# A change to a kernel

A Trainium2 kernel in raw Bass. Each change is traced through the code before it is run; then its result is given, and at the end why.

## The inputs

From the reference program:

~~~python
kernel_name = 'mk_recurrent_d1_jaxref_r4_9e49bf'
~~~

The reference program's inputs, by name, type and shape:

~~~text
L0_attn_hidden_states: float32 [4, 512, 512]
L0_attn_slope_rate: float32 [16, 1, 1]
L0_attn_w_qkv: float32 [6144, 512]
L0_attn_w_gate: float32 [2048, 512]
L0_attn_w_out: float32 [512, 2048]
L0_attn_norm_w: float32 [2048]
L0_ffn_router_weight: float32 [64, 512]
L0_ffn_router_bias: float32 [64]
L0_ffn_expert_bias: float32 [64, 512]
~~~

## The kernel

This version passes the check below. Parts that the changes do not touch are left out, as marked.

~~~python
from contextlib import ExitStack
import concourse.bass as bass
from concourse import mybir
F32 = mybir.dt.float32
F32R = mybir.dt.float32r
ALU = mybir.AluOpType
ACT = mybir.ActivationFunctionType
AX = mybir.AxisListType
NB = 4
T = 512
H = 512
NH = 16
HD = 128
NE = 64
C = 128
NPAIR = NH // 2
CYC = 2 * NPAIR
SLOTS = 28
# ... lines 19 to 31 stand in the diff
        def pb(name):
            return ctx.enter_context(nc.psum_tensor(name, [128, 512], F32))
        def sem(name):
            return ctx.enter_context(nc.semaphore(name))
        dxh = nc.dram_tensor("dxh", (128, 14, T), F32, kind="Internal").ap()
        dxl = nc.dram_tensor("dxl", (128, 14, T), F32, kind="Internal").ap()
        dgd = nc.dram_tensor("dgd", (NB, T, H), F32, kind="Internal").ap()
        XH = sb("XH", [128, 14, T], F32R)
        XL = sb("XL", [128, 14, T], F32R)
# ... lines 41 to 43 left out
        ST = sb("ST", [128, 1024])
        OH = sb("OH", [128, 1024], F32R)
        OL = sb("OL", [128, 1024], F32R)
        Y = sb("Y", [128, 2, 4, H])
        Q = sb("Q", [128, 2, T])
        K = sb("K", [128, 2, T])
        G = sb("G", [128, 2, 2, T])
        VT = sb("VT", [128, 2, 2, T])
        V = sb("V", [128, 2, 4, C])
        P = sb("P", [128, 2, T])
        KD = sb("KD", [128, 3 * C])
        KV = sb("KV", [128, 3, C])
        SQ = sb("SQ", [128, T])
        GH = sb("GH", [128, 2, 2, T], F32R)
        GL = sb("GL", [128, 2, 2, T], F32R)
        SS = sb("SS", [128, 2, T])
# ... lines 60 to 66 stand in the diff
        WT = sb("WT", [128, 2, T], F32R)
        M8 = sb("M8", [128, 4, 8])
        SC = sb("SC", [128, 4, NE])
        mx = sb("mx", [128, 4])
        zs = sb("zs", [128, 4])
        rz = sb("rz", [128, 4])
        sw = sb("sw", [128, 2, 4])
        ident = sb("ident", [128, 128])
# ... lines 75 to 82 stand in the diff
        ve = sb("ve", [128, 2, 2])
        rs = sb("rs", [128, 2, 4, 2])
        nb = sb("nb", [128, 4])
        sv = sb("sv", [128, 4])
        rr = sb("rr", [128, 2, 4])
        BA = pb("BA")
        BS = [pb("BS0"), pb("BS1")]
        BD = pb("BD")
        PS = pb("PS")
        PT = pb("PT")
        PO = pb("PO")
        PX = pb("PX")
# ... lines 95 to 98 left out
        def dsem(name):
            s = sem(name)
            count[s.name] = 0
            return s
        s_x = [dsem(f"s_x{i}") for i in range(NXT)]
        s_xb = [dsem(f"s_xb{i}") for i in range(7)]
        s_us = dsem("s_us")
        s_gl = [dsem(f"s_gl{i}") for i in range(NXT)]
        s_gs = [dsem(f"s_gs{i}") for i in range(NXT)]
        s_tx = [dsem(f"s_tx{i}") for i in range(8)]
        s_tg = [dsem(f"s_tg{i}") for i in range(8)]
# ... lines 110 to 119 stand in the diff
            prog[e].append(f)
        def op(e, f):
            s = done[e]
            count[s.name] += 1
            prog[e].append(lambda eng: f(eng).then_inc(s, 1))
            return s, count[s.name]
        def dma(s, f):
            count[s.name] += 16
            prog["sp"].append(lambda eng: f(eng).then_inc(s, 16))
            return s, count[s.name]
        def wait(e, *tokens):
            for t in tokens:
                if t and t[1] > waited[e].get(t[0].name, 0):
                    waited[e][t[0].name] = t[1]
                    prog[e].append(lambda eng, t=t: eng.wait_ge(t[0], t[1]))
        def f32(ap):
            return ap.bitcast(F32)
        def mm3(eng, o, ah, al, bh, bl_, first, last, skip=False):
# ... lines 138 to 151 stand in the diff
                    e.matmul(b[:, :], zero[:, 0:128], zero, start=True, stop=True)
                for _ in range(WARM):
                    i = e.matmul(PX[:, 0:128], zero[:, 0:128], zero[:, 0:128], start=True, stop=True)
                return i
            tk["warm"] = op("pe", pe)
            op("pool", lambda e: e.memset(half_[:, :], -0.5))
            a = op("pool", lambda e: e.memset(ident[:, :], 0.0))
            wait("pool", a)
# ... lines 160 to 165 stand in the diff
            op("pool", lambda e: e.tensor_scalar(ixq[:, 0:C], ixq[:, 0:C], 0.0, None, ALU.min))
            op("pool", lambda e: e.iota(ixq[:, C:2 * C], [[-1, C]], base=-1, channel_multiplier=0,
                                        allow_small_or_imprecise_dtypes=True))
            op("pool", lambda e: e.memset(ones[:, :], 1.0))
# ... lines 170 to 191 stand in the diff
            tk["rw"] = dma(s_rw, lambda e: e.dma_start(RW, rw))
            for k in range(2):
                tk["eb"] = dma(s_eb, lambda e, k=k: e.dma_start(EB[k * NE:(k + 1) * NE, :], eb))
        def router_parts():
            wait("dve", tk["rw"], tk["eb"])
# ... lines 197 to 199 left out
            op("dve", lambda e: e.tensor_tensor(RX[:, :, 1, :], RW, f32(RX[:, :, 0, :]), ALU.subtract))
            tk["router"] = op("dve", lambda e: e.tensor_tensor(EL[:, :], EB[:, :], f32(EH[:, :]), ALU.subtract))
        xr_free = [None] * NXT
        xr_next = [0]
        def x_tile(b, t, *more):
            k = xr_next[0] % NXT
            xr_next[0] += 1
            wait("sp", xr_free[k], *more)
            return XR[:, k, :], dma(s_x[k], lambda e: e.dma_start(XR[:, k, :], x[b, t * 128:(t + 1) * 128, :])), k
        def x_stats(h, t, tiles):
            wait("dve", tk.get("rs"))
# ... lines 211 to 224 left out
        def x_norm(h, t, tiles):
# ... lines 226 to 231 left out
            n1 = op("act", lambda e: e.activation(a1, a1, ACT.Identity, bias=nb[:, t:t + 1],
                                                  scale=rs[:, h, t, 1:2]))
            tk["xn", h, t] = (n0, n1)
        def first_stats(b, ts, tiles):
            u = ts[0] // 2
            made = []
            for i, t in enumerate(ts):
                wait("dve", tiles[t][1])
                made.append(op("dve", lambda e, i=i, t=t: e.bn_stats(st6[:, 2 * u + i, :], tiles[t][0])))
            for i, t in enumerate(ts):
                wait("dve", made[i])
                a = op("dve", lambda e, i=i, t=t: e.bn_aggr(mv[:, 0, t, b, :], st6[:, 2 * u + i, :]))
            wait("dve", a, tk.get(("ve_read", u)))
            s = slice(ts[0], ts[1] + 1)
            a = op("dve", lambda e: e.tensor_scalar(ve[:, u, :], mv[:, 0, s, b, 1], LN_EPS, None, ALU.add))
            wait("pool", a, tk["half"])
            tk["rs"] = tk["ve_read", u] = a = op("pool", lambda e: e.tensor_tensor(
                rs[:, 0, s, b], ve[:, u, :], half_[:, 0:2], ALU.pow))
            for t in ts:
                tk["rs", 0, t, b] = a
# ... lines 252 to 254 left out
        def first_norm1(ts, tiles):
            s = slice(ts[0], ts[1] + 1)
            wait("dve", tk["rs", 0, ts[0], 1])
            a = op("dve", lambda e: e.scalar_tensor_tensor(nb[:, s], mv[:, 0, s, 1, 0], -1.0, rs[:, 0, s, 1],
                                                           ALU.mult, ALU.mult))
            wait("act", a, tk["rs", 0, ts[0], 1])
            for t in ts:
                ap, tok, k = tiles[t]
                wait("act", tok)
                tk["n1", t] = op("act", lambda e, t=t, ap=ap: e.activation(
                    ap, ap, ACT.Identity, bias=nb[:, t:t + 1], scale=rs[:, 0, t, 1:2]))
        def first_turn(tile, bank, *tokens):
            wait("pe", tk["ident"], *tokens)
            def pe(e):
                for kt in range(4):
                    m = e.transpose(bank[:, kt * 128:(kt + 1) * 128], tile[0][:, kt * 128:(kt + 1) * 128], ident[:, :])
                return m
            d = op("pe", pe)
            if tile[2] is not None:
                xr_free[tile[2]] = d
            return d
        def first_a(t, bank, d):
            s = slice(t * 128, (t + 1) * 128)
            a = bank[:, :].rearrange("p (k n) -> p k n", k=4)
            wait("act", d)
            ha = op("act", lambda e: e.activation(XH[:, 0:4, s], a, ACT.Copy))
            tk["ca", t] = op("act", lambda e: e.activation(
# ... lines 282 to 329 stand in the diff
        stg_free = [None, None, None]
        def w_load(n):
            c, k = divmod(n, 5)
            wait("sp", *(stg_free[n % 3] or ()))
            tk["stg", n] = dma(s_stg[n % 3], lambda e: e.dma_start(
                STG[:, n % 3, :], wp[c % NPAIR, kind(4 * c + k) if k < 4 else k]))
        def w_sums(g):
            c, k = divmod(g, 4)
            n = 5 * c + k
            src = STG[:, n % 3, :]
            a11, a12, a21, a22 = (src[:, i * 256:(i + 1) * 256] for i in range(4))
            s1, s2, s3, s4 = (ST[:, i * 256:(i + 1) * 256] for i in range(4))
            wait("pool", tk["stg", n], tk.get("st_h"), tk.get("st_l"))
            a = op("pool", lambda e: e.tensor_tensor(s1, a21, a22, ALU.add))
            op("pool", lambda e: e.tensor_tensor(s3, a11, a21, ALU.subtract))
            wait("pool", a)
            a = op("pool", lambda e: e.tensor_tensor(s2, s1, a11, ALU.subtract))
            tk["s3", g] = a
            wait("pool", a)
            tk["s4", g] = op("pool", lambda e: e.tensor_tensor(s4, a12, s2, ALU.subtract))
        W_PARTS = [(0, 2, "stg", 0, 2), (2, 5, "s3", 0, 3), (5, 6, "s4", 3, 4), (6, 7, "stg", 3, 4)]
        def w_parts(g, which):
# ... lines 352 to 354 left out
            for i in which:
                b0, b1, of, s0, s1 = W_PARTS[i]
# ... lines 357 to 374 left out
        def o_parts(c):
            n = 5 * c + 4
            src = STG[:, n % 3, :]
            wait("act", tk["stg", n], tk.get(("y", c - 1, 0, 3)), tk.get(("y", c - 1, 1, 3)))
# ... lines 379 to 384 left out
        def product(g, q):
# ... lines 386 to 388 left out
            wb, xb = PROD[q]
            chain = BS[g % 2]
            bank = BA if q in (1, 2) else BD if q in (5, 3) else chain
            first = q in (1, 5)
            wait("pe", tk["w", g, wb])
            if h:
                wait("pe", tk["xb", xb])
            else:
                wait("pe", *first_tokens(xb))
            if q == 1:
                wait("pe", tk.get("ba_free"))
            elif q == 5:
                wait("pe", *tk.get("bd_free", ()))
# ... lines 402 to 409 left out
            def pe(e):
                for kt in range(2):
                    w = slice(wb * 256 + kt * 128, wb * 256 + (kt + 1) * 128)
                    i = mm3(e, bank[:, :], WH[:, u, w], WL[:, u, w], XH[:, 2 * xb + kt, :], XL[:, 2 * xb + kt, :],
                            first and kt == 0, q in (2, 3, 4) and kt == 1, True)
                return i
# ... lines 416 to 418 left out
            if q == 1:
                wait("act", d, tk.get(("bs_free", g % 2)))
# ... lines 421 to 464 left out
        def evict(g, o, b, bank, tok):
            c, k = g // 4, kind(g)
            dst = place(g, o, b)
            func = ACT.Sigmoid if k == GG else ACT.Silu
            src = dst if bank is None else bank[:, :]
            wait("act", tok)
            if bank is not None:
                wait("act", *[t for t in place_free(g, o, b) if t])
            a = op("act", lambda e: e.activation(dst, src, func))
            if k == GV:
                tk["vt", c, o, b] = a
            elif k == GG:
                tk["g", c, o, b] = a
# ... lines 478 to 485 stand in the diff
                for t in range(4):
                    m = e.transpose(PT[:, chunk(t)], VT[:, r, b, chunk(t)], ident[:, :])
                return m
            d = op("pe", pe)
            tk["vt_read", r, b] = d
            wait("act", d, tk.get(("v_read", b)), *tk.pop(("v_first", b), ()))
            a = op("act", lambda e: e.activation(V[:, b, :, :], PT[:, :].rearrange("p (t n) -> p t n", t=4), ACT.Copy))
            tk["v", c, r, b] = a
            tk["pt"] = (a,)
        def scores(c, r, b):
            h = 2 * (c % NPAIR) + r
            q, kk = q_at(c, r, b), k_at(c, r, b)
            wait("pe", tk["q", c, r, b], tk["k", c, r, b], *tk.get("ps", ()))
            def pe(e):
                for k in range(4):
                    m = e.matmul(PS[:, chunk(k)], kk[:, chunk(k)], q[:, chunk(k)], start=True, stop=True)
                return m
# ... lines 503 to 509 stand in the diff
            tk["ps"] = (tk["p", b],)
        def k_turn(c, r, b):
            h = 2 * (c % NPAIR) + r
            kk = k_at(c, r, b)
            wait("pe", tk["k", c, r, b], tk["ident"], *tk.get("pt", ()))
            def pe(e):
                for i in range(3):
                    m = e.transpose(PT[:, chunk(i)], kk[:, chunk(i)], ident[:, :])
                return m
            d = op("pe", pe)
            tk["turned", b] = d
            tk["k_read", b] = (d, tk.get(("score", b)))
            wait("act", d, tk["ke"], tk.get("state"))
            tk["kd"] = op("act", lambda e: e.activation(KD[:, :], PT[:, 0:3 * C], ACT.Copy, scale=KE[:, h:h + 1]))
        def states(c, r, b):
            h = 2 * (c % NPAIR) + r
            wait("pe", tk["kd"], tk["v", c, r, b])
            def pe(e):
                for i in range(3):
                    m = e.matmul(PT[:, chunk(i)], KD[:, chunk(i)], V[:, b, i, :], start=True, stop=True)
# ... lines 530 to 536 stand in the diff
                a = op("dve", lambda e, i=i: e.scalar_tensor_tensor(KV[:, i, :], KV[:, i - 1, :], past,
                                                                    PT[:, chunk(i)], ALU.mult, ALU.add))
            tk["kv"] = a
            tk["pt"] = (a,)
        def inter(c, r, b):
            h = 2 * (c % NPAIR) + r
            q = q_at(c, r, b)
            wait("pe", tk["kv"], *tk.get("po", ()))
            def pe(e):
                for k in (1, 2, 3):
                    m = e.matmul(PO[:, chunk(k)], KV[:, k - 1, :], q[:, chunk(k)], start=(k == 1), stop=False,
                                 skip_group_check=True)
                return m
# ... lines 550 to 557 left out
            def pe(e):
                for k in range(4):
                    m = e.matmul(PO[:, chunk(k)], V[:, b, k, :], P[:, b, chunk(k)], start=False, stop=True,
                                 skip_group_check=True)
                return m
# ... lines 563 to 569 left out
        def squares(c, r, b):
            wait("act", tk["out", c, r, b], tk.get("sq_read"))
# ... lines 572 to 574 left out
            if c % NPAIR == 0 and r == 0:
                wait("pool", tk.get(("rms", b)))
                a = op("pool", lambda e: e.tensor_copy(SS[:, b, :], SQ[:, :]))
            else:
                wait("pool", tk["ss", b])
                a = op("pool", lambda e: e.tensor_tensor(SS[:, b, :], SS[:, b, :], SQ[:, :], ALU.add))
            tk["ss", b] = tk["sq_read"] = a
        def gate(c, r, b):
# ... lines 583 to 586 left out
            wait("dve", tk["kept", r, b] if late else tk["out", c, r, b], tk["g", c, r, b], tk["nw"])
            tk["gf", r, b] = op("dve", lambda e: e.scalar_tensor_tensor(gf, o, NW[:, h:h + 1], gf,
                                                                        ALU.mult, ALU.mult))
        def gate_high(c, r, b):
# ... lines 591 to 593 left out
            wait("act", tk.get(("y", c - 1, b, 3)))
# ... lines 595 to 603 left out
        def ypart(c, b, t, bank=None):
            bank, free = bank or (PX, tk.get("px", ()))
            wait("pe", tk["gl", 0, b], tk["gl", 1, b], tk["o", c], *free)
            def pe(e):
                s = slice(t * 128, (t + 1) * 128)
                for r in range(2):
                    o = slice(r * 512, (r + 1) * 512)
                    i = mm3(e, bank[:, :], GH[:, r, b, s], GL[:, r, b, s], OH[:, o], OL[:, o], r == 0, r == 1)
                return i
# ... lines 613 to 615 left out
            if c % NPAIR == 0:
                wait("dve", tk.get(("y_read", b, t)))
# ... lines 618 to 622 left out
            if bank is PX:
                tk["px"] = (a,)
        L = LG[:, 0:4 * NE].rearrange("p (t e) -> p t e", t=4)
# ... lines 626 to 628 left out
            return a
        def ffn_logits(h, b):
            wait("pe", tk["router"], *tk.get("px", ()))
            if h:
# ... lines 633 to 641 stand in the diff
                    e.matmul(PX[:, :], w, XH[:, i, :], start=(n == 0), stop=False)
                    m = e.matmul(PX[:, :], w, XL[:, i, :], start=False, stop=(n == len(terms) - 1))
                return m
            d = op("pe", pe)
            wait("act", d, tk["rb"], tk.get("lg_read"), tk["router"])
            tk["lg"] = op("act", lambda e: e.activation(LG[:, :], PX[:, :], ACT.Identity, bias=RB[:, 0:1]))
            tk["px"] = (tk["lg"],)
        def ffn_exp(b):
            wait("pe", tk["lg"], *tk.get("px", ()))
            def pe(e):
                for t in range(4):
                    m = e.transpose(PX[:, t * 128:(t + 1) * 128], LG[:, t * 128:(t + 1) * 128], ident[:, :])
                return m
# ... lines 655 to 664 left out
        def ffn_scores(b):
# ... lines 666 to 676 left out
        def ffn_weights(b):
            wait("dve", tk["l"], tk.get(("sw_read", b)))
# ... lines 679 to 683 left out
        def ffn_turn(b):
            wait("pe", tk["wx"], *tk.get("px", ()))
            def pe(e):
                for t in range(4):
                    s = slice(t * 128, (t + 1) * 128)
                    m = e.transpose(PX[:, s], LG[:, s], ident[:, :])
                return m
            d = op("pe", pe)
            tk["lg_read"] = d
            wait("act", d, tk.get(("wt_read", b)))
# ... lines 694 to 697 left out
        def rms_in(b, bank, free=None):
            wait("pe", tk["ss", b], *(tk["ps"] if free is None else free))
            def pe(e):
                for t in range(4):
                    m = e.matmul(bank[:, t * 4:(t + 1) * 4], SS[:, b, t * 128:(t + 1) * 128], ones[:, :],
                                 start=True, stop=True)
                return m
# ... lines 705 to 707 left out
            wait("dve", d, tk.get("rr_made"))
# ... lines 709 to 711 left out
            wait("pool", a, *[tk.get(("y_read", b, t)) for t in range(4)])
# ... lines 713 to 719 left out
        def g_make(h, b, t):
            (ap, tok, k), kg = g_tiles.pop((h, b, t))
            dst = XR[:, kg, :]
            wait("dve", tok, xr_free[kg])
            n = normed(h, t, b, dst, ap)
            xr_free[k] = n
            wait("pe", tk["wt", b], *tk.get("px", ()))
            w = WT[:, b, t * 128:(t + 1) * 128]
            def pe(e):
                e.matmul(PX[:, :], w, EH[:, :], start=True, stop=False)
                return e.matmul(PX[:, :], w, EL[:, :], start=False, stop=True)
# ... lines 731 to 741 left out
        def g_load(h, b, t, ap, s, *free):
            wait("sp", tk["gd", h, b, t], *free)
            return dma(s, lambda e: e.dma_start(ap, dgd[2 * h + b, t * 128:(t + 1) * 128, :]))
        def final(h, b, t, xt, gt, s, en="pool"):
# ... lines 746 to 750 left out
            wait(en, a, xtok)
# ... lines 752 to 754 left out
        U = XR[:, 2:4, :].rearrange("p a n -> p (a n)")[:, 0:7 * C].rearrange("p (k n) -> p k n", k=7)
# ... lines 756 to 764 left out
        def unit_turn(t, kk):
            tiles = tile_of[1, t]
            wait("pe", tk["ident"], *tk["xn", 1, t], *tk.get("px", ()))
            def pe(e):
                for i, (b, kt) in enumerate(((0, kk), (0, kk + 2), (1, kk + 2), (1, kk))):
                    m = e.transpose(PX[:, chunk(i)], tiles[b][0][:, chunk(kt)], ident[:, :])
                return m
            d = op("pe", pe)
            if kk:
                for ap, tok, k in tiles:
                    xr_free[k] = d
            wait("act", d, xr_free[2], xr_free[3])
# ... lines 777 to 793 stand in the diff
            a = op("dve", lambda e: e.tensor_tensor(U.bitcast(F32R), U, f32(UH), ALU.subtract))
            s = slice(t * 128, (t + 1) * 128)
            wait("sp", tk["uh"], a)
            dma(s_us, lambda e: e.dma_start(dxh[:, kk::2, s], f32(UH)))
            d = dma(s_us, lambda e: e.dma_start(dxl[:, kk::2, s], U))
            xr_free[2] = xr_free[3] = tk["uh_free"] = tk["us"] = d
        def x_block(i, free):
            s = slice(2 * i, 2 * i + 2)
            wait("sp", tk["us"], free)
            dma(s_xb[i], lambda e: e.dma_start(f32(XH[:, s, :]), dxh[:, s, :]))
            tk["xb", i] = dma(s_xb[i], lambda e: e.dma_start(f32(XL[:, s, :]), dxl[:, s, :]))
        at = {}
        def plan(s, f, *a):
            at.setdefault(s, []).append((f, a))
# ... lines 808 to 815 left out
        def heads_of(c, base):
            steps = (k_turn, scores, states, inter, intra, gate, gate_high, gate_low)
            for r, s in ((0, base + 7), (1, base + 21)):
                for b, o in ((0, (7, 7, 9, 11, 13, 13, 14, 15)), (1, (11, 10, 13, 15, 17, 17, 18, 19))):
                    for f, k in zip(steps, o):
# ... lines 821 to 827 stand in the diff
            for s, f, r, b in ((9, v_turn, 0, 0), (11, v_turn, 0, 1), (20, v_turn, 1, 0), (24, v_turn, 1, 1),
                               (14, k_turn, 0, 0), (14, scores, 0, 0), (15, states, 0, 0), (17, inter, 0, 0),
                               (19, intra, 0, 0), (19, save, 0, 0),
                               (17, scores, 0, 1), (18, k_turn, 0, 1), (19, states, 0, 1), (21, inter, 0, 1),
                               (23, intra, 0, 1), (23, save, 0, 1),
                               (21, k_turn, 1, 0), (21, scores, 1, 0), (22, states, 1, 0), (25, inter, 1, 0),
                               (26, intra, 1, 0), (26, save, 1, 0),
                               (24, k_turn, 1, 1), (24, scores, 1, 1), (26, states, 1, 1), (28, inter, 1, 1),
                               (30, intra, 1, 1), (30, save, 1, 1),
                               (24, gate, 0, 0), (25, gate_high, 0, 0), (26, gate_low, 0, 0), (27, gate_all, 1, 0),
                               (28, gate_all, 0, 1), (30, gate_all, 1, 1)):
                plan(base + s, f, c, r, b)
        tile_of = {}
        def load_tiles(h, t):
# ... lines 842 to 881 stand in the diff
            k = xr_next[0] % NXT
            xr_next[0] += 1
            fin[b, t] = (*xt, XR[:, k, :], g_load(0, b, t, XR[:, k, :], s_gl[k], xr_free[k]), k)
        def final_first(b, t):
            xa, xtok, k, ga, gtok, kg = fin[b, t]
            xr_free[kg], xr_free[k] = final(0, b, t, (xa, xtok), (ga, gtok), s_out[k])
        base = SLOTS * NPAIR
# ... lines 889 to 960 stand in the diff
            h = c // NPAIR
            last = g + 1 == 4 * CYC
            for i, (n, q) in enumerate(((g, 6), (g, 5), (g, 2), (g, 7), (g + 1, 1), (g, 4), (g, 3))):
                if (n == g or not last) and ("prod", n, q) not in tk:
                    product(n, q)
# ... lines 966 to 970 left out
        base = SLOTS * (CYC - 1)
# ... lines 972 to 979 left out
        def tail_load(i, b, t, sx, sg):
            (xa, xf), (ga, gf) = sx, sg
            wait("sp", *xf)
            xt = dma(s_tx[i], lambda e: e.dma_start(xa, x[2 + b, t * 128:(t + 1) * 128, :]))
# ... lines 984 to 1011 left out
        with nc.Block() as block:
            @block.tensor
            def _(eng):
# ... lines 1015 to 1017 left out
            def _(eng):
# ... lines 1019 to 1021 left out
            def _(eng):
# ... lines 1023 to 1025 left out
            def _(eng):
# ... lines 1027 to 1029 left out
            def _(eng):
                for f in prog["sp"]:
                    f(eng)
def layout(a):
# ... lines 1034 to 1036 left out
    rb = np.asarray(a["L0_ffn_router_bias"])
    qkv, gate, wo = (np.asarray(a[f"L0_attn_w_{n}"]) for n in ("qkv", "gate", "out"))
    heads = qkv.reshape(NH, 3, HD, H)
    wp = np.empty((NPAIR, 5, 128, 1024), qkv.dtype)
    for p in range(NPAIR):
        h0, h1 = 2 * p, 2 * p + 1
        wp[p, 0] = np.concatenate([tiles(heads[h0, 2]), tiles(heads[h1, 2])], 1)
        wp[p, 1] = np.concatenate([tiles(heads[h0, 0]), tiles(heads[h0, 1])], 1)
        wp[p, 2] = np.concatenate([tiles(gate[h * HD:(h + 1) * HD]) for h in (h0, h1)], 1)
        wp[p, 3] = np.concatenate([tiles(heads[h1, 0]), tiles(heads[h1, 1])], 1)
        wp[p, 4] = np.concatenate([wo[:, h * HD:(h + 1) * HD].T for h in (h0, h1)], 1)
# ... lines 1048 to 1057 stand in the diff
    import numpy as np
    import concourse.bacc as bacc
    from concourse.bass_utils import run_bass_kernel_spmd
    nc = bacc.Bacc("TRN2", target_bir_lowering=False, num_devices=1, dynamic_dma_scratch_size=1024)
    arrays, args = {}, []
    for name, a in layout(inputs).items():
        arrays[f"in_{name}"] = a = np.ascontiguousarray(a)
        args.append(nc.dram_tensor(f"in_{name}", a.shape, mybir.dt.from_np(a.dtype), kind="ExternalInput").ap())
    out = nc.dram_tensor("out_0", (NB, T, H), F32, kind="ExternalOutput").ap()
    build(nc, *args, out)
    r = run_bass_kernel_spmd(nc, [arrays], core_ids=[0])
    return r.results[0]["out_0"]
~~~

## The check

Each version is built for the chip and then run in the instruction-level simulator with its race detector on. The run must end, and the outputs must be finite and agree with the reference within bounds. A version can fail by a data race, a semaphore race, a deadlock, NaN or inf, wrong values, a read of memory that it has not written, or a refusal by the build. The simulator fills memory that was never written with NaN and refuses most reads of bytes that still belong to an earlier tile.

## Change 1, to the kernel above

~~~diff
--- before.py
+++ after.py
@@ -19,13 +19,14 @@
 DQW = 2 * C
 LN_EPS = 1e-5
 RMS_EPS = 1e-6
-WARM = 16
+WARM = 8
+EARLY = 6
 NXT = 4
-X11, X21, X22, XT1, XT2, XT3, XT4 = range(7)
+X11, X21, X22, XT3, XT1, XT2, XT4 = range(7)
 A11, A12, AS1, AS2, AS3, AS4, A22 = range(7)
 PROD = {1: (A11, X11), 2: (A12, X21), 3: (AS4, X22), 4: (A22, XT4), 5: (AS1, XT1), 6: (AS2, XT2), 7: (AS3, XT3)}
 GV, GQ0, GG, GQ1 = range(4)
-def build(nc, x, wp, nw, slope, rw, rb, eb, out):
+def build(nc, x, wp, small, rw, eb, out):
     with ExitStack() as ctx:
         def sb(name, shape, dt=F32):
             return ctx.enter_context(nc.sbuf_tensor(name, shape, dt))
@@ -60,7 +61,6 @@
         DQ = sb("DQ", [128, NH, DQW])
         XR = sb("XR", [128, NXT, H])
         RX = sb("RX", [128, 4, 2, NE], F32R)
-        RB = sb("RB", [128, 1])
         EH = sb("EH", [128, H], F32R)
         EL = sb("EL", [128, H], F32R)
         LG = sb("LG", [128, T])
@@ -75,8 +75,8 @@
         ones = sb("ones", [128, 4])
         half_ = sb("half_", [128, 4])
         ik = sb("ik", [128, 1])
-        NW = sb("NW", [128, NH])
-        SL = sb("SL", [128, NH])
+        SMALL = sb("SMALL", [128, 2 * NH + 1])
+        SL, NW, RB = SMALL[:, 0:NH], SMALL[:, NH:2 * NH], SMALL[:, 2 * NH:2 * NH + 1]
         KE = sb("KE", [128, NH])
         st6 = sb("st6", [128, 4, 6])
         mv = sb("mv", [128, 2, 4, 2, 2])
@@ -110,10 +110,8 @@
         s_to = [dsem(f"s_to{i}") for i in range(8)]
         s_xs = [dsem(f"s_xs{i}") for i in range(4)]
         s_stg = [dsem(f"s_stg{i}") for i in range(3)]
-        s_sl = dsem("s_sl")
-        s_nw = dsem("s_nw")
+        s_sm = dsem("s_sm")
         s_rw = dsem("s_rw")
-        s_rb = dsem("s_rb")
         s_eb = dsem("s_eb")
         s_out = [dsem(f"s_out{i}") for i in range(NXT)]
         def raw(e, f):
@@ -138,14 +136,17 @@
             eng.matmul(o, ah, bh, start=first, stop=False, skip_group_check=skip)
             eng.matmul(o, ah, bl_, start=False, stop=False, skip_group_check=skip)
             return eng.matmul(o, al, bh, start=False, stop=last, skip_group_check=skip)
+        def chunk(k):
+            return slice(k * C, (k + 1) * C)
         zero = P[:, 1, :]
-        ixq = P[:, 0, 0:DQW]
+        ixq = DQ[:, NH - 1, :]
+        neg = KD[:, 0:128]
         tk = {}
         def constants():
             tk["zero"] = op("dve", lambda e: e.memset(zero, 0.0))
             a = op("dve", lambda e: e.memset(sv[:, :], 0.0))
             wait("act", a)
-            op("act", lambda e: e.activation(sv[:, :], sv[:, :], ACT.Exp))
+            tk["sv"] = op("act", lambda e: e.activation(sv[:, :], sv[:, :], ACT.Exp))
             wait("pe", tk["zero"])
             def pe(e):
                 for b in BS:
@@ -160,6 +161,11 @@
             tk["ident"] = op("pool", lambda e: e.affine_select(
                 out=ident[:, :], in_=ident[:, :], compare_op=ALU.not_equal, fill=1.0, base=0,
                 pattern=[[-1, 128]], channel_multiplier=1))
+            a = op("pool", lambda e: e.memset(neg, 0.0))
+            wait("pool", a)
+            tk["neg"] = op("pool", lambda e: e.affine_select(
+                out=neg, in_=neg, compare_op=ALU.not_equal, fill=-1.0, base=0,
+                pattern=[[-1, 128]], channel_multiplier=1))
             a = op("pool", lambda e: e.iota(ixq[:, 0:C], [[-1, C]], base=0, channel_multiplier=1,
                                             allow_small_or_imprecise_dtypes=True))
             wait("pool", a)
@@ -170,22 +176,32 @@
             tk["ix"] = op("pool", lambda e: e.iota(ik[:, :], [[0, 1]], base=1 - C, channel_multiplier=1,
                                                    allow_small_or_imprecise_dtypes=True))
             tk["half"] = tk["ix"]
-        def decays():
+        def decays(lo, hi):
             wait("act", tk["sl"], tk["ix"])
-            for h in range(NH):
+            for h in range(lo, hi):
                 a = op("act", lambda e, h=h: e.activation(DQ[:, h, :], ixq, ACT.Exp, scale=SL[:, h:h + 1]))
-                tk["decay", h // 4] = a
-            tk["ixq"] = a
-            tk["ke"] = op("act", lambda e: e.activation(KE[:, :], SL[:, :], ACT.Exp, scale=ik[:, 0:1]))
-        def decays_masked(g):
-            hs = slice(4 * g, 4 * g + 4)
-            wait("pool", tk["decay", g])
-            tk["dq", g] = op("pool", lambda e: e.affine_select(
+                tk["decay", h] = a
+        def decays_masked(lo, hi):
+            hs = slice(lo, hi)
+            wait("pool", tk["decay", hi - 1])
+            a = op("pool", lambda e: e.affine_select(
                 out=DQ[:, hs, 0:C], in_=DQ[:, hs, 0:C], compare_op=ALU.is_ge, fill=0.0, base=0,
-                pattern=[[0, 4], [1, C]], channel_multiplier=-1))
-        def small_loads():
-            tk["nw"] = dma(s_nw, lambda e: e.dma_start(NW[:, :], nw))
-            tk["rb"] = dma(s_rb, lambda e: e.dma_start(RB[:, :], rb))
+                pattern=[[0, hi - lo], [1, C]], channel_multiplier=-1))
+            for h in range(lo, hi):
+                tk["dq", h] = a
+        def end_decays():
+            tk["ke"] = op("act", lambda e: e.activation(KE[:, :], SL, ACT.Exp, scale=ik[:, 0:1]))
+            wait("act", tk["sv"])
+            op("act", lambda e: e.activation(sv[:, :], sv[:, :], ACT.Silu))
+        def keep_warm(*tokens):
+            wait("pe", *tokens)
+            def pe(e):
+                for _ in range(WARM):
+                    i = e.matmul(BD[:, 0:128], zero[:, 0:128], zero[:, 0:128], start=True, stop=True)
+                return i
+            op("pe", pe)
+        def small_load():
+            tk["sl"] = tk["nw"] = tk["rb"] = dma(s_sm, lambda e: e.dma_start(SMALL[:, :], small))
         RW = LG[:, 0:4 * NE].rearrange("p (a e) -> p a e", a=4)
         EB = SQ
         def router_loads():
@@ -282,48 +298,55 @@
                 Y[:, 0, t, :].rearrange("p (k n) -> p k n", k=4), a, ACT.Copy))
             wait("dve", tk["ca", t])
             tk["xa", 0, t] = op("dve", lambda e: e.tensor_tensor(XL[:, 0:4, s], a, f32(XH[:, 0:4, s]), ALU.subtract))
-        mixes = tuple(a.rearrange("p (k n) -> p k n", k=8) for a in (
-            K[:, :, :].rearrange("p a n -> p (a n)"), V[:, :, :, :].rearrange("p a k n -> p (a k n)"),
-            Y[:, 1, 0:2, :].rearrange("p a n -> p (a n)"), Y[:, 1, 2:4, :].rearrange("p a n -> p (a n)")))
-        def first_mix(t, bank, d):
-            s = slice(t * 128, (t + 1) * 128)
-            b = bank[:, :].rearrange("p (k n) -> p k n", k=4)
+        def first_blocks(t, t0, t1, bank, more, j, *tokens):
+            wait("pe", tk["n1", t], tk["neg"], *tokens)
+            a, b = t0[t][0], t1[t][0]
+            def pe(e):
+                for k in range(2):
+                    e.transpose(bank[:, chunk(k)], b[:, chunk(2 + k)], ident[:, :])
+                for o, pos, sub in ((bank[:, 256:512], b[:, 256:512], b), (more[:, j * 256:(j + 1) * 256], b, a)):
+                    for k in range(2):
+                        e.matmul(o[:, chunk(k)], pos[:, chunk(k)], ident[:, :], start=True, stop=False)
+                        m = e.matmul(o[:, chunk(k)], sub[:, chunk(k)], neg, start=False, stop=True)
+                return m
+            tk["d1", t] = d = op("pe", pe)
+            xr_free[t1[t][2]] = d
+        mixes = tuple(a.rearrange("p (k n) -> p k n", k=4) for a in (
+            K[:, 0, :], K[:, 1, :], V[:, 0, :, :].rearrange("p k n -> p (k n)"),
+            V[:, 1, :, :].rearrange("p k n -> p (k n)")))
+        def first_views(t, bank, more, j):
+            return (slice(t * 128, (t + 1) * 128), bank[:, :].rearrange("p (k n) -> p k n", k=4),
+                    more[:, j * 256:(j + 1) * 256].rearrange("p (k n) -> p k n", k=2), mixes[t])
+        def first_mix(t, bank, more, j):
+            s, b, m, tt = first_views(t, bank, more, j)
             at_ = Y[:, 0, t, :].rearrange("p (k n) -> p k n", k=4)
-            tt = mixes[t]
-            wait("dve", d, tk["ca", t])
-            a = op("dve", lambda e: e.tensor_tensor(tt[:, 0:2, :], b[:, 0:2, :], at_[:, 0:2, :], ALU.subtract))
+            wait("dve", tk["d1", t], tk["ca", t])
+            a = op("dve", lambda e: e.tensor_tensor(tt[:, 0:2, :], b[:, 2:4, :], at_[:, 0:2, :], ALU.add))
             wait("dve", a)
-            a = op("dve", lambda e: e.tensor_tensor(tt[:, 2:4, :], b[:, 2:4, :], tt[:, 0:2, :], ALU.subtract))
+            a = op("dve", lambda e: e.tensor_tensor(tt[:, 2:4, :], at_[:, 2:4, :], tt[:, 0:2, :], ALU.subtract))
+            wait("act", tk["d1", t])
+            tk["hb", t] = op("act", lambda e: e.activation(XH[:, 4:8, s], b, ACT.Copy))
+            tk["hm", t] = op("act", lambda e: e.activation(XH[:, 8:10, s], m, ACT.Copy))
             wait("act", a)
-            tk["hb", t] = op("act", lambda e: e.activation(XH[:, 4:6, s], b[:, 2:4, :], ACT.Copy))
-            wait("dve", a)
-            op("dve", lambda e: e.tensor_tensor(tt[:, 4:6, :], tt[:, 2:4, :], at_[:, 0:2, :], ALU.subtract))
-            a = op("dve", lambda e: e.tensor_tensor(tt[:, 6:8, :], at_[:, 2:4, :], tt[:, 2:4, :], ALU.subtract))
-            wait("act", a)
-            tk["ht", t] = op("act", lambda e: e.activation(XH[:, 6:14, s], tt, ACT.Copy))
-        def first_low(t, bank):
-            s = slice(t * 128, (t + 1) * 128)
-            b = bank[:, :].rearrange("p (k n) -> p k n", k=4)
-            tt = mixes[t]
-            wait("dve", tk["hb", t])
-            tk["xb0", t] = op("dve", lambda e: e.tensor_tensor(XL[:, 4:6, s], b[:, 2:4, :], f32(XH[:, 4:6, s]),
-                                                               ALU.subtract))
-            k = 6 if t < 2 else 4
-            wait("pool", tk["ht", t])
-            tk["xt", 0, t, "pool"] = op("pool", lambda e: e.tensor_tensor(
-                XL[:, 6:6 + k, s], tt[:, 0:k, :], f32(XH[:, 6:6 + k, s]), ALU.subtract))
-            wait("dve", tk["ht", t])
-            tk["xt", 0, t, "dve"] = op("dve", lambda e: e.tensor_tensor(
-                XL[:, 6 + k:14, s], tt[:, k:8, :], f32(XH[:, 6 + k:14, s]), ALU.subtract))
+            tk["ht", t] = op("act", lambda e: e.activation(XH[:, 10:14, s], tt, ACT.Copy))
+        def first_low(t, bank, more, j):
+            s, b, m, tt = first_views(t, bank, more, j)
+            wait("dve", tk["hm", t])
+            tk["xb0", t] = op("dve", lambda e: e.tensor_tensor(XL[:, 4:8, s], b, f32(XH[:, 4:8, s]), ALU.subtract))
+            tk["xm0", t] = op("dve", lambda e: e.tensor_tensor(XL[:, 8:10, s], m, f32(XH[:, 8:10, s]), ALU.subtract))
+            en = "pool" if t < 3 else "dve"
+            wait(en, tk["ht", t])
+            tk["xt", 0, t] = op(en, lambda e: e.tensor_tensor(XL[:, 10:14, s], tt, f32(XH[:, 10:14, s]), ALU.subtract))
         def first_tokens(xb):
             for t in range(4):
                 if xb < 2:
                     yield tk["xa", 0, t]
-                elif xb == X22:
+                elif xb in (X22, XT3):
                     yield tk["xb0", t]
+                elif xb == XT1:
+                    yield tk["xm0", t]
                 else:
-                    yield tk["xt", 0, t, "pool"]
-                    yield tk["xt", 0, t, "dve"]
+                    yield tk["xt", 0, t]
         def kind(g):
             c, k = divmod(g, 4)
             return (GV, GQ0, GQ1, GG)[k] if c == CYC - 1 else k
@@ -478,8 +501,6 @@
             else:
                 tk["k" if o else "q", c, int(k == GQ1), b] = a
             return a
-        def chunk(k):
-            return slice(k * C, (k + 1) * C)
         def v_turn(c, r, b):
             wait("pe", tk["vt", c, r, b], tk["ident"], *tk.get("pt", ()))
             def pe(e):
@@ -503,7 +524,7 @@
             d = op("pe", pe)
             tk["score", b] = d
             tk["k_read", b] = (d, tk.get(("turned", b)))
-            wait("dve", d, tk["dq", h // 4], tk.get(("p_read", b)), tk["ixq"])
+            wait("dve", d, tk["dq", h], tk.get(("p_read", b)))
             tk["p", b] = op("dve", lambda e: e.tensor_tensor(
                 P[:, b, :].rearrange("p (k m) -> p k m", k=4), PS[:, :].rearrange("p (k m) -> p k m", k=4),
                 DQ[:, h, 0:C].unsqueeze(1).to_broadcast([128, 4, C]), ALU.mult))
@@ -530,7 +551,7 @@
                 return m
             tk["state"] = s = op("pe", pe)
             past = DQ[:, h, 2 * C - 1:2 * C]
-            wait("dve", s, tk.get("inter"), tk["dq", h // 4])
+            wait("dve", s, tk.get("inter"), tk["dq", h])
             a = op("dve", lambda e: e.tensor_copy(KV[:, 0, :], PT[:, chunk(0)]))
             for i in (1, 2):
                 wait("dve", a)
@@ -633,9 +654,7 @@
                 wait("pe", *[tk["xb", i] for i in range(7)])
             else:
                 wait("pe", *first_tokens(X11), *first_tokens(X22), *first_tokens(XT1))
-            terms = [(0, 0), (1, 1), (2, 2), (3, 3)] if b == 0 else [(0, 0), (0, 6), (1, 1), (1, 7), (2, 4), (3, 5)]
-            if b:
-                terms = [(0, 0), (0, 6), (1, 1), (1, 7), (2, 4), (3, 5)]
+            terms = [(0, 0), (1, 1), (2, 2), (3, 3)] if b == 0 else [(0, 0), (0, 8), (1, 1), (1, 9), (2, 4), (3, 5)]
             def pe(e):
                 for n, (kt, i) in enumerate(terms):
                     w = RX[:, kt, :, :].rearrange("p k e -> p (k e)")
@@ -777,17 +796,19 @@
             tk["ua"] = op("act", lambda e: e.activation(
                 U[:, 0:4, :], PX[:, :].rearrange("p (k n) -> p k n", k=4), ACT.Copy))
             tk["px"] = (tk["ua"],)
+        def unit_sub(o, x_, y_):
+            return op("dve", lambda e: e.tensor_tensor(U[:, o, :], x_, y_, ALU.subtract))
         def unit_mix(t, kk):
-            def sub(o, x_, y_):
-                return op("dve", lambda e: e.tensor_tensor(U[:, o, :], x_, y_, ALU.subtract))
             wait("dve", tk["ua"])
-            a = sub(XT1, U[:, XT1, :], U[:, X11, :])
+            a = unit_sub(XT1, U[:, XT3, :], U[:, X11, :])
             wait("dve", a)
-            a = sub(XT2, U[:, X22, :], U[:, XT1, :])
-            wait("dve", a)
-            sub(XT3, U[:, XT2, :], U[:, X11, :])
-            a = sub(XT4, U[:, X21, :], U[:, XT2, :])
-            wait("act", a, tk.get("uh_free"), tk["wt_read", 0], tk["wt_read", 1])
+            tk["um"] = unit_sub(XT2, U[:, X22, :], U[:, XT1, :])
+        def unit_more(t, kk):
+            wait("dve", tk["um"])
+            unit_sub(XT3, U[:, XT2, :], U[:, X11, :])
+            tk["um"] = unit_sub(XT4, U[:, X21, :], U[:, XT2, :])
+        def unit_high(t, kk):
+            wait("act", tk["um"], tk.get("uh_free"), tk["wt_read", 0], tk["wt_read", 1])
             tk["uh"] = op("act", lambda e: e.activation(UH, U, ACT.Copy))
         def unit_low(t, kk):
             wait("dve", tk["uh"])
@@ -821,7 +842,8 @@
                         plan(s + k, f, c, r, b)
             for s, r, b in ((9, 0, 0), (11, 0, 1), (21, 1, 0), (25, 1, 1)):
                 plan(base + s, v_turn, c, r, b)
-            for b, ss in ((0, (38, 40, 42, 44)), (1, (46, 48, 50, 52))):
+            for b, ss in (((0, (38, 40, 42, 44)), (1, (46, 48, 50, 52))) if c + 2 < CYC else
+                          ((0, (38, 39, 40, 41)), (1, (42, 43, 44, 45)))):
                 for t, s in enumerate(ss):
                     plan(base + s, ypart, c, b, t)
         def last_heads(c, base):
@@ -842,40 +864,41 @@
             tile_of[h, t] = [x_tile(2 * h + i, t) for i in range(2)]
         for c in range(CYC):
             b0 = SLOTS * c
-            plan(b0 + 25, o_parts, c)
+            plan(b0 + (27 if c + 1 < CYC else 18), o_parts, c)
             for k in range(4):
                 g = 4 * c + k
                 if g + 2 < 4 * CYC:
-                    s = SLOTS * c + 7 * k
+                    s = SLOTS * c + 7 * k + (k == 0)
                     plan(s + 2, w_sums, g + 2)
                     plan(s + 3, w_parts, g + 2, (0,))
                     plan(s + 4, w_parts, g + 2, (1,))
-                    plan(s + 7, w_parts, g + 2, (2, 3))
+                    plan(s + 7 - (k == 0), w_parts, g + 2, (2, 3))
         for c in range(CYC):
             (heads_of if c + 1 < CYC else last_heads)(c, SLOTS * c)
         for h in range(2):
             for b in range(2):
-                base = SLOTS * (NPAIR * h + b)
-                plan(base + 27, ffn_logits, h, b)
-                plan(base + 29, ffn_exp, b)
-                plan(base + 30, ffn_scores, b)
-                plan(base + 31, ffn_weights, b)
-                plan(base + 33, ffn_turn, b)
-                base = SLOTS * (NPAIR * h + 2 + b)
+                base = SLOTS * ((NPAIR + 1) * h + b)
+                for s, f, *a in ((27, ffn_logits, h, b), (29, ffn_exp, b), (31, ffn_scores, b), (33, ffn_weights, b),
+                                 (35, ffn_turn, b)):
+                    plan(base + s, f, *a)
+                if h == 0:
+                    lo, hi = (EARLY, 11) if b == 0 else (11, NH)
+                    plan(base + 29, decays, lo, hi)
+                    plan(base + 31, decays_masked, lo, hi)
+                base += 2 * SLOTS
                 for t, s in enumerate((27, 29, 32, 35)):
                     plan(base + s - 5, g_tile_load, h, b, t)
                     plan(base + s, g_make, h, b, t)
         plan(2, router_loads)
         plan(12, router_parts)
-        for t, (load, stats, norm, s0, s1) in enumerate(((126, 130, 136, 139, 147), (148, 151, 155, 157, 167),
-                                                         (168, 171, 174, 176, 185), (186, 189, 193, 195, 203))):
+        for t, (load, stats, norm, s0, s1) in enumerate(((121, 124, 126, 131, 145), (147, 150, 153, 159, 173),
+                                                         (174, 176, 178, 181, 189), (190, 192, 194, 201, 207))):
             plan(load, x_second, t)
             plan(stats, x_second_stats, t)
             plan(norm, x_second_norm, t)
             for kk, s in enumerate((s0, s1)):
-                plan(s, unit_turn, t, kk)
-                plan(s + 1, unit_mix, t, kk)
-                plan(s + 2, unit_low, t, kk)
+                for i, f in enumerate((unit_turn, unit_mix, unit_more, unit_high, unit_low)):
+                    plan(s + i, f, t, kk)
         fin = {}
         def final_load(b, t):
             xt = x_tile(b, t)
@@ -889,72 +912,64 @@
         plan(base + 11, rms, 0)
         plan(base + 15, rms, 1)
         for i, (b, t) in enumerate((b, t) for b in range(2) for t in range(4)):
-            plan(base + 13 + 2 * i, final_load, b, t)
-            plan(base + 17 + 2 * i, final_first, b, t)
-        tk["sl"] = dma(s_sl, lambda e: e.dma_start(SL[:, :], slope.partition_broadcast(128)))
+            plan(base + 13 + 3 * i, final_load, b, t)
+            plan(base + 17 + 3 * i, final_first, b, t)
         t0 = [(G[:, t // 2, t % 2, :], dma(s_xs[t], lambda e, t=t: e.dma_start(
             G[:, t // 2, t % 2, :], x[0, t * 128:(t + 1) * 128, :])), None) for t in range(4)]
-        w_load(0)
+        small_load()
         t1 = [x_tile(1, t) for t in range(4)]
-        w_load(1)
-        w_load(2)
-        small_loads()
+        for n in range(3):
+            w_load(n)
         constants()
-        decays()
         first_stats(0, (0, 1), t0)
         first_stats(0, (2, 3), t0)
         d0 = []
         banks0 = (PS, PT, PO, PX)
-        banks1 = (BD, PS, PT, PO)
         for t in range(4):
             n = first_norm0(t, t0[t])
             d0.append(first_turn(t0[t], banks0[t], n, tk["warm"]))
-        for t in range(2):
-            first_a(t, banks0[t], d0[t])
+        decays(0, EARLY)
+        end_decays()
+        decays_masked(0, EARLY)
+        keep_warm()
+        first_stats(1, (0, 1), t1)
+        first_a(0, PS, d0[0])
+        first_a(1, PT, d0[1])
         w_parts(0, (0,))
-        w_sums(0)
-        first_stats(1, (0, 1), t1)
-        for t in range(2, 4):
-            first_a(t, banks0[t], d0[t])
-        w_parts(0, (1,))
         first_norm1((0, 1), t1)
         first_stats(1, (2, 3), t1)
+        first_a(2, PO, d0[2])
+        first_a(3, PX, d0[3])
+        w_sums(0)
+        first_norm1((2, 3), t1)
+        pairs = ((BD, BS[1], 0), (PS, BS[1], 1), (PT, PX, 0), (PO, PX, 1))
+        free = ((), (tk["xa", 0, 0],), (tk["xa", 0, 1], tk["xa", 0, 3]), (tk["xa", 0, 2],))
+        for t in range(4):
+            first_blocks(t, t0, t1, *pairs[t], *free[t])
+        first_mix(0, *pairs[0])
+        w_parts(0, (1,))
+        first_mix(1, *pairs[1])
+        first_low(0, *pairs[0])
+        product(0, 1)
+        first_mix(2, *pairs[2])
+        first_low(1, *pairs[1])
+        product(0, 2)
+        first_mix(3, *pairs[3])
+        first_low(2, *pairs[2])
+        first_low(3, *pairs[3])
+        keep_warm(tk["xt", 0, 1], tk["xb0", 0])
         w_parts(0, (2, 3))
-        d1 = [first_turn(t1[0], BD, tk["n1", 0]), first_turn(t1[1], PS, tk["n1", 1], tk["xa", 0, 0])]
-        product(0, 1)
-        first_mix(0, BD, d1[0])
-        first_norm1((2, 3), t1)
-        d1.append(first_turn(t1[2], PT, tk["n1", 2], tk["xa", 0, 1]))
-        d1.append(first_turn(t1[3], PO, tk["n1", 3], tk["xa", 0, 2]))
-        first_mix(1, PS, d1[1])
-        first_low(0, BD)
-        product(0, 2)
         w_parts(1, (0,))
-        first_mix(2, PT, d1[2])
-        first_low(1, PS)
-        product(1, 1)
-        first_mix(3, PO, d1[3])
-        first_low(2, PT)
-        first_low(3, PO)
-        product(1, 2)
         w_sums(1)
         w_parts(1, (1, 2, 3))
-        for g in range(4):
-            decays_masked(g)
-        wait("pe", tk["xt", 0, 1, "dve"], tk["xa", 0, 3])
-        def keep_warm(e):
-            for _ in range(WARM):
-                i = e.matmul(PX[:, 0:128], zero[:, 0:128], zero[:, 0:128], start=True, stop=True)
-            return i
-        tk["warm"] = op("pe", keep_warm)
         tk["bd_free"], tk["ps"], tk["pt"], tk["po"], tk["px"] = (
-            (tk["xb0", 0],), (tk["xb0", 1],), (tk["xb0", 2],), (tk["xb0", 3],), (tk["xa", 0, 3],))
-        last_low = (tk["xt", 0, 3, "pool"], tk["xt", 0, 3, "dve"])
+            (tk["xb0", 0],), (tk["xb0", 1],), (tk["xb0", 2],), (tk["xb0", 3],), (tk["xm0", 3],))
+        tk["bs_free", 1] = tk["xm0", 1]
         for b in range(2):
-            tk["k_read", b] = last_low
-            tk["v_first", b] = last_low
+            tk["k_read", b] = (tk["xt", 0, b],)
+            tk["v_first", b] = (tk["xt", 0, 2 + b],)
             for o in range(2):
-                tk["g_read", o, b] = d0[3]
+                tk["g_read", o, b] = tk["d1", 3]
         for g in range(4 * CYC):
             c, k = divmod(g, 4)
             s = SLOTS * c + 7 * k
@@ -1048,10 +1063,10 @@
     return {
         "x": np.asarray(a["L0_attn_hidden_states"]),
         "wp": wp,
-        "nw": np.asarray(a["L0_attn_norm_w"]).reshape(NH, HD).T,
-        "slope": np.asarray(a["L0_attn_slope_rate"]).reshape(NH),
+        "small": np.concatenate([np.tile(np.asarray(a["L0_attn_slope_rate"]).reshape(1, NH), (128, 1)),
+                                 np.asarray(a["L0_attn_norm_w"]).reshape(NH, HD).T,
+                                 np.concatenate([rb, np.zeros_like(rb)]).reshape(2 * NE, 1)], 1),
         "rw": np.asarray(a["L0_ffn_router_weight"]).T.reshape(4, 128, NE).transpose(1, 0, 2),
-        "rb": np.concatenate([rb, np.zeros_like(rb)]).reshape(2 * NE, 1),
         "eb": np.asarray(a["L0_ffn_expert_bias"]),
     }
 def kernel(**inputs):
~~~

### Trace

1. Hunks in order.
 - Constants: WARM 8, EARLY 6. X order becomes X11, X21, X22, XT3, XT1, XT2, XT4. `build` takes `small`.
 - RB, NW and SL become views of SMALL [128, 33] on one semaphore, s_sm.
 - `ixq` moves from P to `DQ[:, NH - 1, :]`. `neg` is `KD[:, 0:128]`. A token "sv" is added.
 - `decays` takes a head range; `end_decays`, `keep_warm` (bank BD) and `small_load` are new.
 - `first_blocks` builds X22, XT3 and XT1 on PE in `bank` and `more`. Mixes live in K and V. `first_mix`, `first_low` and `first_tokens` follow.
 - "dq" is keyed by head; logits terms use blocks 8 and 9; `unit_mix` is split.
 - Plan slots move. The prologue is rewritten with pairs (BD, BS1, 0), (PS, BS1, 1), (PT, PX, 0), (PO, PX, 1), and `tk["bs_free", 1] = tk["xm0", 1]`.
 - The host array `small` is built.

2. SMALL. The host concatenates (128,16) slopes, (128,16) norm weights and (128,1) bias, which is 33 columns. The views are 0:16, 16:32 and 32:33. `tk["sl"] = tk["nw"] = tk["rb"]` is one DMA of 16 increments on its own semaphore. This closes.

3. ixq in head 15's row. `decays(0, 6)`, `decays(6, 11)` and `decays(11, 16)` all read it, and h = 15 is the last instruction and rewrites the row in place, elementwise. The pool mask for 11..15 waits `tk["decay", hi - 1]`, which is head 15. Heads 6..10 are made at slots 29 and 31, while head 6 belongs to pair c = 3, base 84. Heads 11..15 are made at 57 and 59, while head 11 belongs to c = 5, base 140. Head 5 (c = 2) is in the early group. DVE waits `tk["dq", h]` in `scores` and in `states`, ahead of the read in `inter`. This closes.

4. neg in KD. Pool writes it and `first_blocks` waits `tk["neg"]`. The first overwrite is in `k_turn`, where ACT waits `d`, a later PE operation than every `first_blocks`. MATMULs complete in program order by the Trainium skill's TensorE page, so the reads are over. `zero` in `P[:, 1, :]` is replaced only after a score operation later than both `keep_warm` calls. `end_decays` waits `tk["sv"]`. These close.

5. Algebra of the blocks. With a = first tile and b = second: bank columns 0:256 hold b chunks 2,3 transposed, which is X22. Columns 256:512 hold b(2,3) − b(0,1), which is XT3. `more` holds b(0,1) − a(0,1), which is XT1. XH 4:8 and 8:10 match indices 2, 3 and 4. The old XT2 is X22 − XT1 = X22 − X12 + X11, and the new one is XT3 + X11, the same. XT4 = X21 − XT2 fills the last pair of 10:14. The logits terms (0, 8) and (1, 9) rebuild X12 as X11 + XT1. In `unit_mix`, PX's fourth block (b = 1, chunk kk) lands at U index 3, and `U[:, XT3, :]` reads it before `unit_more` rewrites it. The values close.

6. Buffers. Mix t = 0, 1 in K is released by `tk["xt", 0, b]`; t = 2, 3 in V by `tk["xt", 0, 2 + b]`. Each xt waits ht, the ACT reader. G is held by `tk["d1", 3]`. PX is released by xm0 of tile 3, which follows the xm0 of tile 2 on DVE. The second `keep_warm` writes BD after xb0 of tile 0, which waited hm and hence hb. The DVE add of that tile came earlier on DVE. This closes.

7. Bank sharing while PE writes. Could ACT's `tk["hm", 0]`, reading BS1 columns 0:256, meet `first_blocks(1)` writing columns 256:512? ACT waits only `tk["d1", 0]`; the second block waits `tk["n1", 1]` and `tk["xa", 0, 0]`. No printed wait orders the two. The bytes are disjoint but the bank is one. The PSUM page calls such an overlap a collision when it happens in time. ACT still has `first_norm1((2, 3), t1)` ahead of hm, so PE is likely past it. For tile 2 in PX, ACT first waits product(0, 1)'s `d`, issued on PE after `first_blocks(3)`; that one closes.

8. ACT against DVE on one bank. The old `first_mix` let ACT read `b` only after the DVE reads, through `wait("act", a)`. The new one gives both engines only `tk["d1", t]`: DVE reads `b[:, 2:4, :]` while `tk["hb", t]` reads all of `b`. They are unordered reads of one bank. A hazard on the chip, by the same page; whether it is met depends on timing and on whether reads count.

9. What state does BS1 need? `constants()` runs, for each bank in BS, `e.matmul(b[:, :], zero[:, 0:128], zero, start=True, stop=True)`, which sets the written bits of all 512 columns of BS0 and BS1. In `product`, `chain = BS[g % 2]` and `first = q in (1, 5)`. Products 1 and 2 go to BA, 5 and 3 to BD, and 4, 6 and 7 to the chain. So the chain is never started with start=True. At q == 1, ACT waits `d` and `tk.get(("bs_free", g % 2))`, which is the wait of a copy seeding the chain from BA. Its line is left out, but without a seed the chain would keep the earlier product's sums. PE then adds with start=False.

10. Does `first_blocks` preserve those bits? For `more` = BS1 it issues `e.matmul(o[:, chunk(k)], pos[:, chunk(k)], ident[:, :], start=True, stop=False)`. By the PSUM page, a starting matmul clears the bits of the whole 2 KiB bank on the 32-partition quadrants its output touches, and sets only its own columns there. By hand on BS1:
 - tile 0, k = 0: bits on 0:128;
 - tile 0, k = 1: bits on 128:256 only;
 - tile 1, k = 0: bits on 256:384 only;
 - tile 1, k = 1: bits on 384:512 only.
 The passing `inter` shows that the simulator clears per bank too: `start=(k == 1)` only, after which chunks 2, 3 and 0 rely on cleared bits.

11. Is BS1 re-armed before g = 1? `keep_warm` writes BD, and the warm matmul over BS ran before these blocks. `tk["bs_free", 1]` orders the seed in time but changes no bits, and ACT writes never set them. For g = 1, the first chain product therefore overwrites columns 0:384 instead of adding, and the product A11·X11 is lost there; columns 384:512 add correctly. The overwrite sets the bits again, so g = 3 and later are sound. BS0 is untouched, so g = 0 is sound.

12. Effect: g = 1 is the query/key projection of pair 0 (`GQ0`). Outputs derived from the chain are finite but miss a whole Strassen term for three tiles of tokens. The attention output of that head in the first half is wrong by far more than rounding, before any nonlinearity could hide it.

13. Weighing. The cleared bits in BS1 happen on every schedule and raise no error of their own; only the comparison finds them. The unordered bank accesses of steps 7 and 8 are possible, touch disjoint bytes or are read against read, and would be reported earlier as a race if the detector judges whole banks. No space, deadlock or semaphore fault was found. The forecast is wrong values, with a bank conflict as the main alternative.

Verdict before the run: it gives wrong values (chance of passing: 6 in 100).

### Result

The version failed with a data race.

~~~text
PsumBankConflict: PSUM bank conflict (core 0): Activation READ(BD) and the earlier DVE READ(BD) both use PSUM bank 3, partitions 0-31, and nothing orders them: the earlier instruction is DVE instruction #33 and engine Activation is only synchronized with DVE instructions through #32.
Prior Instruction I-8158 : DVE TensorTensor wait:S[s_pe]>=7 out=[dt.float32@K_set:[[1024, 128], [1, 256]]] in=[dt.float32@BD_set+256:[[512, 128], [1, 256]], dt.float32@Y_set:[[4096, 128], [1, 256]]] op=AluOpType.add  update:S[s_dve]++1
Current Instruction I-6036 : ACT Activation wait:S[s_pe]>=7 out=[dt.float32r@XH_set+2048:[[7168, 128], [512, 4], [1, 128]]] in=[dt.float32@BD_set:[[512, 128], [1, 512]], 0, 1, 0] func=ActivationFunctionType.Copy  update:S[s_act]++1
~~~

## Trying a fix

Step 8: ACT I-6036 (`hb`) and DVE I-8158 (the add) share BD; ACT knows DVE only through #32, not #33. ACT must wait `a`. `hm` against the next block or the previous `xm0` is the same slip in BS1 and PX. Step 10's lost BS1 bits need re-arming.

~~~diff
--- before.py
+++ after.py
@@ -325,5 +325,5 @@
             wait("dve", a)
             a = op("dve", lambda e: e.tensor_tensor(tt[:, 2:4, :], at_[:, 2:4, :], tt[:, 0:2, :], ALU.subtract))
-            wait("act", tk["d1", t])
+            wait("act", tk["d1", t | 1], a)
             tk["hb", t] = op("act", lambda e: e.activation(XH[:, 4:8, s], b, ACT.Copy))
             tk["hm", t] = op("act", lambda e: e.activation(XH[:, 8:10, s], m, ACT.Copy))
@@ -949,14 +949,16 @@
         first_mix(0, *pairs[0])
         w_parts(0, (1,))
+        first_low(0, *pairs[0])
         first_mix(1, *pairs[1])
-        first_low(0, *pairs[0])
         product(0, 1)
         first_mix(2, *pairs[2])
         first_low(1, *pairs[1])
         product(0, 2)
+        first_low(2, *pairs[2])
         first_mix(3, *pairs[3])
-        first_low(2, *pairs[2])
         first_low(3, *pairs[3])
         keep_warm(tk["xt", 0, 1], tk["xb0", 0])
+        wait("pe", tk["xm0", 1])
+        op("pe", lambda e: e.matmul(BS[1][:, :], zero[:, 0:128], zero, start=True, stop=True))
         w_parts(0, (2, 3))
         w_parts(1, (0,))
~~~

ACT reads each bank after the DVE add and after both blocks of a pair. With `first_low` ahead of the partner's `first_mix`, `a` also covers the earlier `xm0`. The zero matmul follows `xm0` of tile 1 and precedes product(1, 1), so all 512 columns of BS1 add again. Every new wait names an operation already issued, so no cycle forms. The remaining risk is a fault in the moved plan slots or in left-out lines, which the first stop hid. Chance of passing: 77 in 100.

The patched version passed the check.

The pass confirms that the added order and the re-armed BS1 satisfy the check; the hunks were not tested apart, and nothing was run on a chip. It cures the fault but over-orders slightly: `hb` and `hm` also wait for the second DVE operation, which reads no bank, and `hb` for the partner's block. Of "in BS1 and PX", the next-block slip is in BS1 only; step 7 shows PX ordered.

## Why change 1 failed

The deciding rule is on the Trainium skill's PSUM page: two engines must not access one bank and quadrant at once, reads against reads included. The page measured ScalarE-read with VectorE-read raising the error on 20 of 20 executes, mostly with wrong data. A chip would be harmed whenever the two reads overlap, which a shared release makes likely (not run).

Before the change, `first_mix` had ACT wait on the DVE subtractions before `tk["hb", t]`, so the bank reads were ordered.

The bits follow a second rule of that page, on which no run reported: ScalarE and VectorE writes never set them, so only a TensorE instruction could arm BS1 again.

The trace in hindsight. Step 8 found the exact pair but left open "whether reads count". The PSUM page it cites settles that. Step 13 then demoted it to possible and ranked wrong values first. The detector needs a missing order, not an overlap in time, and this pair is met before any output is compared.

Step 7 likewise excused a missing order with "PE is likely past it". The trace also missed that in `BS[1]` the DVE `tk["xm0", 0]` and ACT `tk["hm", 1]` have no wait between them, and that in `PX` the same holds for the DVE `tk["xm0", 2]` and ACT `tk["hm", 3]`.

The bits argument of steps 9 to 11 follows from the printed lines and the PSUM page, with the seeding copy left out; its wrong values were not run. The patched version re-arms all of `BS[1]` after `tk["xm0", 1]`, so its pass does not show what the cleared bits would have done.

To carry over. When a change moves or weakens a wait between any two of TensorE, ScalarE and VectorE, list every pair of their accesses to one PSUM bank and quadrant and demand an order for each, by a wait of its own or through other waits, reads against reads included.
